# A change to a kernel

A Trainium2 kernel in raw Bass. Each change is traced through the code before it is run; then its result is given, and at the end why.

## The inputs

From the reference program:

~~~python
kernel_name = 'mk_xattn_seq_d4_seqx_r8_741e6a'
~~~

The reference program's inputs, by name, type and shape:

~~~text
x: float32 [8, 256, 256]
ctx_1024: float32 [8, 1601, 128]
pos_1xS: int32 [1, 256]
mask_BxS2_bk0: bool [8, 1601]
mask_BxS_ik0: int32 [8, 256]
L0_xattn_ln_q_g: float32 [256]
L0_xattn_ln_q_b: float32 [256]
L0_xattn_Wq: float32 [256, 1024]
L0_xattn_Wkv: float32 [128, 2048]
L0_xattn_Wo: float32 [1024, 256]
L0_xattn_attn_gate: float32 [1]
L0_xattn_ln_ff_g: float32 [256]
L0_xattn_ln_ff_b: float32 [256]
L0_xattn_W1: float32 [256, 1024]
L0_xattn_W2: float32 [1024, 256]
L0_xattn_ff_gate: float32 [1]
L1_xattn_ln_in_w: float32 [256]
L1_xattn_ln_post_attn_w: float32 [256]
L1_xattn_ln_post_cross_w: float32 [256]
L1_xattn_v_qkv: float32 [256, 768]
L1_xattn_l_qkv: float32 [256, 768]
L1_xattn_v_dense: float32 [256, 256]
L1_xattn_l_dense: float32 [256, 256]
L1_xattn_cq_w: float32 [256, 128]
L1_xattn_ckv_w: float32 [128, 256]
L1_xattn_cdense_w: float32 [128, 256]
L1_xattn_v_gate: float32 [256, 688]
L1_xattn_v_up: float32 [256, 688]
L1_xattn_v_down: float32 [688, 256]
L1_xattn_l_gate: float32 [256, 688]
L1_xattn_l_up: float32 [256, 688]
L1_xattn_l_down: float32 [688, 256]
L2_xattn_W_mem: float32 [256, 128]
L2_xattn_W_gate: float32 [256, 512]
L2_xattn_b_gate: float32 [256]
L2_xattn_norm_w: float32 [256]
L3_xattn_ln_q_g: float32 [256]
L3_xattn_ln_q_b: float32 [256]
L3_xattn_Wq: float32 [256, 1024]
L3_xattn_Wkv: float32 [128, 2048]
L3_xattn_Wo: float32 [1024, 256]
L3_xattn_attn_gate: float32 [1]
L3_xattn_ln_ff_g: float32 [256]
L3_xattn_ln_ff_b: float32 [256]
L3_xattn_W1: float32 [256, 1024]
L3_xattn_W2: float32 [1024, 256]
L3_xattn_ff_gate: float32 [1]
~~~

## The kernel

This version passes the check below. Parts that the changes do not touch are left out, as marked.

~~~python
# ... lines 1 to 3 stand in the diff
ALU = mybir.AluOpType
ACT = mybir.ActivationFunctionType
AX_X = mybir.AxisListType.X
AXES_XY = mybir.AxisListType.XY
F32 = mybir.dt.float32
I32 = mybir.dt.int32
U8 = mybir.dt.uint8
F32R = mybir.dt.float32r
P = 128
B = 8
Q = 256
D = 256
C = 128
S = 1601
NT = B * Q // P
KT = (S + P - 1) // P
SP = KT * P
# ... lines 21 to 25 left out
CHUNK = (S + 7) // 8 * 2
S_EVEN = 4 * CHUNK
SCORE_CHUNKS = [(c, min(BANK, S - c)) for c in range(0, S, BANK)]
EVEN_CHUNKS = [(c, CHUNK) for c in range(0, S_EVEN, CHUNK)]
TURN_GROUPS = [range(k, min(k + 4, KT)) for k in range(0, KT, 4)]
def by_bank(ps):
    return ps[:, :].rearrange("p (c k) -> p c k", k=BANK)[:, :, 0:CHUNK]
def by_chunk(sb):
    return sb[:, :].rearrange("p (c k) -> p c k", k=CHUNK)
# ... lines 35 to 44 left out
    def sb(self, name, shape, dt=F32):
        return self.ctx.enter_context(self.nc.sbuf_tensor(f"{self.name}_{name}", shape, dt))
    def ps(self, name, shape, dt=F32):
        return self.ctx.enter_context(self.nc.psum_tensor(f"{self.name}_{name}", shape, dt))
    def sem(self, name):
        self.sems.append(self.nc.alloc_semaphore(f"{self.name}_{name}"))
        return self.sems[-1]
    def block(self):
        return self.ctx.enter_context(self.nc.Block())
def load_phase(nc, st, io):
    with Phase(nc, "load") as ph:
# ... lines 56 to 70 left out
def tile_statistics(dve, st, j):
    return dve.bn_stats(st.stats[:, bass.ds(j, 1), :].squeeze(1), st.X[:, bass.ds(j, 1), :].squeeze(1))
def row_statistics(dve, chain, stats, rows, eps, rms, root_asked, root_taken):
    even, odd = stats[:, :, 1], stats[:, :, 4]
    chain(dve.tensor_tensor(rows[:, 2, :], even, odd, ALU.add))
    chain(dve.tensor_tensor(rows[:, 3, :], even, odd, ALU.subtract))
# ... lines 77 to 88 left out
class Chain:
    def __init__(self, eng, sem):
        self.eng, self.sem, self.count = eng, sem, 0
    def __call__(self, instruction):
        instruction.then_inc(self.sem, 1)
        self.count += 1
        self.wait()
    def add(self, n):
        self.count += n
    def wait(self):
        self.eng.wait_ge(self.sem, self.count)
class GatedWeights:
    def __init__(self, ph, st, io, name, heads, width, scale, gate):
        self.st, self.io, self.name, self.scale, self.gate = st, io, name, scale, gate
        self.wq = ph.sb("wq", [width, heads, D])
        self.wk = ph.sb("wk", [width, heads, C])
# ... lines 105 to 112 left out
    def load(self, sp):
        st, io, name = self.st, self.io, self.name
        sp.dma_start(self.wq[:, :, :], io[f"{name}_wq"]).then_inc(self.loaded, 16)
        sp.dma_start(self.wk[:, :, :], io[f"{name}_wk"]).then_inc(self.loaded, 16)
        sp.dma_start(self.g[:, 0:1], io[self.gate].to_broadcast([P, 1])).then_inc(self.wo_loaded, 16)
        sp.dma_start(st.Wo[:, :], io[f"{name}_wo"].rearrange("p t d -> p (t d)")).then_inc(self.wo_loaded, 16)
        sp.dma_start(st.Wv[:, :], io[f"{name}_wv"]).then_inc(self.wo_loaded, 16)
        sp.wait_ge(self.wo_loaded, 48)
    def tensor(self, pe):
        pe.wait_ge(self.loaded, 32)
        for n, (h0, f) in enumerate(self.groups):
            if n >= 4:
                pe.wait_ge(self.copied, n - 3)
            for i in range(4):
                ins = pe.matmul(self.prod[n % 4][:, i * C:(i + 1) * C], self.wq[:, h0 + i, f * P:(f + 1) * P],
                                self.wk[:, h0 + i, :], start=True, stop=True)
            ins.then_inc(self.made, 1)
    def scalar(self, act):
        for n, (h, f) in enumerate(self.groups):
            act.wait_ge(self.made, n + 1)
            act.activation(self.st.A[:, f, h * C:(h + 4) * C], self.prod[n % 4][:, :], ACT.Copy,
# ... lines 134 to 141 left out
class SplitWeights:
    def __init__(self, ph, st, io, make_pieces):
        self.io, self.pieces = io, make_pieces(ph, st)
        self.loaded = [ph.sem(f"piece{i}_loaded") for i in range(len(self.pieces))]
        self.hi_ready = ph.sem("hi_ready")
    def load(self, sp):
        for loaded, (inputs, staging, hi, lo) in zip(self.loaded, self.pieces):
            at = 0
            for name in inputs:
                source = self.io[name]
                source = source.rearrange("p a c -> p (a c)")
                sp.dma_start(staging[:, at:at + source.shape[1]], source).then_inc(loaded, 16)
                at += source.shape[1]
    def tensor(self, pe):
        pass
    def scalar(self, act):
        for loaded, (inputs, staging, hi, lo) in zip(self.loaded, self.pieces):
            act.wait_ge(loaded, 16 * len(inputs))
            act.activation(hi, staging, ACT.Copy).then_inc(self.hi_ready, 1)
    def gpsimd(self, pool):
        for i, (inputs, staging, hi, lo) in enumerate(self.pieces):
# ... lines 163 to 166 left out
def norm_phase(nc, st, io, name, kind, gain=None, shift=None, eps=0.0, beside=None, fresh=False):
    with Phase(nc, name) as ph:
# ... lines 169 to 233 left out
        def _(act):
# ... lines 235 to 244 left out
            with act.Fori(0, NT // 2) as i:
                for par in range(2):
                    j = 2 * i + par
                    act.wait_ge(turn_done, j + 3)
                    for f in range(2):
                        to = st.XT[:, f, bass.ts(j, P)]
                        src = turned[par][:, f * P:(f + 1) * P]
                        if kind == "ln":
                            ins = act.activation(to, src, ACT.Identity, scale=gs[:, 0, f:f + 1],
                                                 bias=gs[:, 1, f:f + 1])
# ... lines 255 to 259 left out
def memory_attention_phase(nc, st, io):
    with Phase(nc, "memory") as ph:
        ctxT = [ph.sb(f"ctxT{i}", [P, S_EVEN]) for i in range(2)]
# ... lines 263 to 276 left out
        ctx_loaded = [ph.sem(f"ctx_loaded{i}") for i in range(2)]
# ... lines 278 to 280 left out
        scored = ph.sem("scored")
# ... lines 282 to 303 left out
        def _(sp):
            def load(b, par):
                sp.dma_start(ctxT[par][:, :], io["ctxT"][bass.ds(b, 1), :, :].rearrange("a c s -> (a c) s")).then_inc(ctx_loaded[par], 16)
                sp.dma_start(ctx[par][:, :, :], io["ctx"][bass.ds(b, 1), :, :, :].rearrange("a p k c -> (a p) k c")).then_inc(ctx_loaded[par], 16)
# ... lines 308 to 318 left out
        def _(pe):
            pe.sem_inc(turned, 2 * NG)
            def scores(b, par, qt):
                pe.wait_ge(g_copied, b + 2)
                pe.wait_ge(maxed, 2 * b + qt + 1)
                for c, w in SCORE_CHUNKS:
                    ins = pe.matmul(ps_s[:, c:c + w], g_sb[par][:, qt * P:(qt + 1) * P], ctxT[par][:, c:c + w],
                                    start=True, stop=True)
                ins.then_inc(scored, 1)
            def make_g(b):
                pe.wait_ge(g_copied, b + 1)
                for f in range(2):
                    ins = pe.matmul(ps_g, st.A[:, f, 0:C], st.XT[:, f, bass.ts(b, Q)], start=(f == 0), stop=(f == 1))
# ... lines 332 to 354 left out
            def first():
                make_g(0)
                pe.wait_ge(ctx_loaded[0], 32)
                scores(0, 0, 0)
                make_g(1)
                scores(0, 0, 1)
                turn(0, 0, range(NG))
            def step(b, par, half, at_end):
                pe.wait_ge(ctx_loaded[par], 32 * (half + 1))
                scores(b, par, 0)
# ... lines 365 to 371 left out
                scores(b, par, 1)
                output(b - 1)
                turn(b, 0, range(NG))
            def last():
# ... lines 376 to 378 left out
            drive(pe, first, step, last)
        @block.vector
        def _(dve):
# ... lines 382 to 384 left out
            def rowmax(b, qt):
                dve.wait_ge(scored, 2 * b + qt + 1)
# ... lines 387 to 397 left out
            def finish(b, par):
# ... lines 399 to 403 left out
                for qt in range(2):
                    ins = dve.tensor_scalar(st.MC[:, bass.ds(2 * b + qt, 1), :].squeeze(1), ps_o[:, qt, :], inv[:, qt:qt + 1], None, ALU.mult)
# ... lines 406 to 417 left out
            def last():
                copy_turned(B - 1, 1, 1)
                finish(B - 1, 1)
            drive(dve, first, step, last)
        @block.scalar
        def _(act):
            act.sem_inc(g_copied, 1)
            act.sem_inc(turn_act, 1)
            def copy_g(b, par):
                act.wait_ge(g_made, b + 1)
                act.activation(g_sb[par][:, :], ps_g, ACT.Copy).then_inc(g_copied, 1)
            def exponential(b, par, qt):
                act.wait_ge(maxed, 2 * b + qt + 2)
                act.activation(probs[qt][:, :], probs[qt][:, :], ACT.Exp, scale=-1.0, bias=negmax[:, qt:qt + 1],
                               accum_out=rowsum[:, par, qt:qt + 1]).then_inc(exped, 1)
            def copy_turned(b, qt, par):
                for g in (0, 2):
                    tiles = TURN_GROUPS[g]
                    act.wait_ge(turned, NG * (2 * b + qt + 2) + g + 1)
                    act.activation(pT[par][:, tiles[0]:tiles[-1] + 1, qt * P:(qt + 1) * P],
                                   ps_t[0][:, :].rearrange("p (k q) -> p k q", q=P), ACT.Copy).then_inc(turn_act, 1)
            def copy_u(b):
                act.wait_ge(pv_done, b + 1)
                act.activation(u_sb[:, :], ps_u, ACT.Copy).then_inc(u_copied, 1)
# ... lines 442 to 455 left out
            def last():
                copy_turned(B - 1, 1, 1)
                copy_u(B - 1)
            drive(act, first, step, last)
def grouped_attention_phase(nc, st, io, name, heads, width):
    HG = P // width
    NJ = heads // HG
    J_ALL = B * NJ
    W = HG * Q
# ... lines 465 to 467 left out
    assert HG == 2 and NJ == 8 and V_PARTS == 7 and (NJ * KT) % 4 == 0
    FILLS_IN_LOOP = [{2: (0, 0), 5: (0, 1), 8: (0, 2)}, {8: (0, 6)}, {8: (1, 3)}, {}, {8: (2, 3)}, {}, {8: (3, 3)}, {}]
    FILLS_BEHIND = [[(0, 3), (0, 4), (0, 5)]] + [[(1 + j // 2, f) for f in ((4, 5, 6) if j % 2 else (0, 1, 2))]
                                                 for j in range(NJ - 2)] + [[]]
# ... lines 472 to 484 stand in the diff
        x_lo = ph.sb("x_lo", [P, 2, Q], F32R)
        a_hi = ph.sb("a_hi", [P, 2, HG * C], F32R)
        a_lo = ph.sb("a_lo", [P, 2, HG * C], F32R)
        wv_hi = [ph.sb(f"wv_hi{i}", [P, 2 * P], F32R) for i in range(2)]
        wv_lo = [ph.sb(f"wv_lo{i}", [P, 2 * P], F32R) for i in range(2)]
        g_hi = ph.sb("g_hi", [P, W], F32R)
        g_lo = ph.sb("g_lo", [P, W], F32R)
# ... lines 492 to 497 left out
        u_sb = ph.sb("u_sb", [P, Q])
        ps_s = [ph.ps(f"ps_s{i}", [P, BANK]) for i in range(4)]
        ps_x = ph.ps("ps_x", [P, BANK])
        ps_v = ph.ps("ps_v", [P, BANK])
        ps_u = ph.ps("ps_u", [P, BANK])
        ps_m = ph.ps("ps_m", [P, BANK])
# ... lines 504 to 510 stand in the diff
        a_ready = ph.sem("a_ready")
        wv_ready = ph.sem("wv_ready")
        ctx_hi_ready = ph.sem("ctx_hi_ready")
        ctx_ready = ph.sem("ctx_ready")
# ... lines 515 to 517 left out
        scored = ph.sem("scored")
        taken = ph.sem("taken")
# ... lines 520 to 526 left out
        v_made = ph.sem("v_made")
# ... lines 528 to 534 left out
        dve_passed = ph.sem("dve_passed")
        act_passed = ph.sem("act_passed")
        pool_passed = ph.sem("pool_passed")
        block = ph.block()
# ... lines 539 to 544 stand in the diff
            for b in range(1, B - 1):
                for j in range(NJ):
                    slot(b, j, False, False)
            for j in range(NJ):
# ... lines 549 to 576 stand in the diff
                pool.wait_ge(exped, NG * J + 1)
                pool.sem_inc(pool_passed, 1)
                if not (first and j < 2):
                    pool.wait_ge(sums_made, J - 1)
                pool.tensor_tensor(both, p[:, 0:0 + 2, :], p[:, 2:2 + 2, :], ALU.add).then_inc(added_up, 1)
                for n, k in enumerate(range(4, 12, 2)):
                    pool.wait_ge(added_up, ADDS * J + n + 1)
                    pool.sem_inc(pool_passed, 1)
# ... lines 585 to 587 left out
                pool.sem_inc(pool_passed, 1)
                pool.tensor_tensor(one, one, other, ALU.add).then_inc(added_up, 1)
                pool.wait_ge(added_up, ADDS * J + 6)
                pool.sem_inc(pool_passed, 1)
# ... lines 592 to 623 stand in the diff
                    if j == 0:
                        pe.wait_ge(x_ready, b + 1)
                for i in heads_of:
                    steps = [(a, x, f) for a, x in ((a_hi, x_hi), (a_hi, x_lo), (a_lo, x_hi)) for f in range(2)]
                    for n, (a, x, f) in enumerate(steps):
                        ins = pe.matmul(ps_m[:, i * Q:(i + 1) * Q], a[:, f, i * C:(i + 1) * C], x[:, f, :],
                                        start=(n == 0), stop=(n == len(steps) - 1))
                if heads_of[-1] == HG - 1:
                    ins.then_inc(g_made, 1)
            def make_v(b, fill):
                i, part = fill
                n = FILLS * b + FILL_ORDER.index(fill)
                if part == 0:
                    pe.wait_ge(wv_ready, NJ // 2 * b + i + 1)
                pe.wait_ge(v_taken, n)
                for k in range(2 * part, min(2 * part + 2, KT)):
# ... lines 640 to 648 stand in the diff
                for k in PV_RUNS[run]:
                    w = min(P, S - k * P)
                    for i in range(HG):
                        head = j % 2 * P + i * width
# ... lines 653 to 666 left out
            def take_sums(J, j):
                pe.wait_ge(added_up, ADDS * (J + 1))
                for i in range(HG):
# ... lines 670 to 678 left out
            def slot(b, j, first, last):
                J = NJ * b + j
                started = not (first and j == 0)
                finishing = not (first and j < 2)
                ending = last and j == NJ - 1
# ... lines 684 to 694 stand in the diff
                        make_v(b, fills_in_loop[k])
                fills = list(FILLS_BEHIND[j])
                if started:
                    pe.wait_ge(exped, NG * J)
                    pe.wait_ge(v_taken, FILLS * b + V_PARTS * ((j - 1) // 2 + 1))
# ... lines 700 to 712 left out
                if not ending:
                    if finishing and not ahead:
                        pe.wait_ge(x_added, J - 1)
                    make_g(b + (j + 1) // NJ, J + 1, (j + 1) % NJ, [i for i in range(HG) if i not in ahead])
# ... lines 717 to 740 left out
        def _(dve):
            def running_max(J, j, k):
                tile = probs[j % 2][:, k, :]
                dve.wait_ge(taken, KT * J + k + 1)
# ... lines 745 to 753 left out
            def shift(J, j, n):
                tiles = GROUPS[n]
                s = probs[j % 2][:, (tiles[0]):(tiles[-1]) + 1, :]
                count = len(tiles)
                if n == 0:
                    dve.wait_ge(m_ready, J + 1)
                dve.tensor_tensor(s, s, ps_x[:, :].unsqueeze(1).to_broadcast([P, count, W]), ALU.subtract).then_inc(shifted, 1)
# ... lines 761 to 771 stand in the diff
            def normalise(J):
                dve.wait_ge(inverted, J + 1)
                dve.tensor_tensor(u_sb[:, :], ps_u[:, 0:Q], inv_rows[:, :], ALU.mult).then_inc(u_ready, 1)
            def add(J, b):
                dve.wait_ge(out_made, J + 1)
                x = st.X[:, bass.ds(2 * b, 2), :]
# ... lines 778 to 783 left out
            def slot(b, j, first, last):
                J = NJ * b + j
                started = not (first and j == 0)
                finishing = not (first and j < 2)
                ending = last and j == NJ - 1
                for k in range(KT):
                    running_max(J, j, k)
# ... lines 791 to 799 stand in the diff
                shift(J, j, 1)
                shift(J, j, 2)
                if started:
                    invert(J - 1)
# ... lines 804 to 809 left out
            dve.tensor_scalar(bias[:, :].rearrange("p (b k) -> p b k", k=KT),
                              mask_in[:, :].bitcast(U8).rearrange("p (b k) -> p b k", k=16)[:, :, 0:KT],
                              MASKED, -MASKED, ALU.mult, ALU.add).then_inc(bias_made, 1)
            dve.wait_ge(bias_made, 1)
# ... lines 814 to 824 stand in the diff
            add(J - 2, B - 1)
            invert(J - 1)
            normalise(J - 1)
            add(J - 1, B - 1)
            take_statistics(J - 1, B - 1)
        @block.scalar
        def _(act):
# ... lines 832 to 838 stand in the diff
                act.activation(s, s, ACT.Exp).then_inc(exped, 1)
            def take_v(b, fill):
                i, part = fill
                tiles = min(2, KT - 2 * part)
                w = min(P, S - 2 * part * P)
                act.wait_ge(v_made, FILLS * b + FILL_ORDER.index(fill) + 1)
                act.activation(v_sb[i % 2][0:w, 2 * part:2 * part + tiles, :],
                               ps_v[0:w, 0:2 * P * tiles].rearrange("p (k c) -> p k c", c=2 * P),
                               ACT.Copy).then_inc(v_taken, 1)
# ... lines 848 to 856 stand in the diff
                ending = last and j == NJ - 1
                fills_in_loop = FILLS_IN_LOOP[j]
# ... lines 859 to 875 stand in the diff
                    g_high(J + 1)
                if FILLS_BEHIND[j]:
# ... lines 878 to 885 stand in the diff
    NP = heads // 2
    NJ = heads // HG
    P_ALL, J_ALL = B * NP, B * NJ
    PAD = P // HG
    VW = width + 1
    SCALE = width ** -0.5
    W = CHUNK
    ROWS = 80
    M0 = 96
    assert PAD == 4 * width and NP == 8 and len(EVEN_CHUNKS) == 4 and KT == 13 and len(TURN_GROUPS) == 4
    PIECES = [range(0, 4), range(4, 7), range(7, 10), range(10, KT)]
    PIECE_AT = [{2: 2, 6: 3}, {6: 0, 11: 1}]
# ... lines 898 to 900 left out
    with Phase(nc, name) as ph:
        flat_a = st.A[:, :, :].rearrange("p a c -> p (a c)")
        k_hi = flat_a[:, 0:S_EVEN].bitcast(F32R)
        k_lo = flat_a[:, S_EVEN:2 * S_EVEN].bitcast(F32R)
        ctx = st.Bw[:, 0:S_EVEN]
        v_cols = heads * VW + PAD - VW + 1
        v_sb = st.Bw[:, S_EVEN:S_EVEN + KT * v_cols].rearrange("p (k c) -> p k c", c=v_cols)
# ... lines 908 to 913 left out
        sums_of = ph.sb("sums_of", [P, HG])
# ... lines 915 to 918 left out
        kx = [ph.sb(f"kx{i}", [P, S_EVEN], F32R) for i in range(4)]
# ... lines 920 to 923 left out
        inv = ph.sb("inv", [P, 2, HG])
        inv_wide = ph.sb("inv_wide", [P, 2, HG, PAD])
# ... lines 926 to 931 left out
        ctx_loaded = ph.sem("ctx_loaded")
# ... lines 933 to 942 left out
        v_made = ph.sem("v_made")
        v_taken = ph.sem("v_taken")
        scored = ph.sem("scored")
# ... lines 946 to 961 left out
        act_passed = ph.sem("act_passed")
        pool_passed = ph.sem("pool_passed")
# ... lines 964 to 975 left out
        def _(sp):
            def load_context(b):
                sp.dma_start(ctx, io["ctxT"][bass.ds(b, 1), :, :].rearrange("a c s -> (a c) s")).then_inc(ctx_loaded, 16)
            def spread(p):
                src = slice(2 * width * p, 2 * width * (p + 1))
                for k_part, q_part, at in ((k_hi, q_hi, 0), (k_hi, q_lo, 16), (k_lo, q_hi, 32), (k_lo, q_lo, 64)):
                    rows = slice(at, at + 2 * width)
                    sp.dma_start(kx[p % 4][rows, :].bitcast(F32), k_part[src, :].bitcast(F32)).then_inc(k_spread[p % 4], 16)
                    sp.dma_start(q_mixed[p % 2][rows, :].bitcast(F32), q_part[src, :].bitcast(F32)).then_inc(q_spread[p % 2], 16)
            def slot(b, p, first, last):
                n = NP * b + p
                if p == 2 and not last:
                    sp.wait_ge(v_made, 4 * b + 4)
                    sp.sem_inc(sp_passed, 1)
                    load_context(b + 1)
                if last and p >= 4:
# ... lines 992 to 1019 left out
        def _(pool):
            def pick(b, p):
                n = NP * b + p
                pool.wait_ge(q_spread[p % 2], 64 * (NP // 2 * b + p // 2 + 1))
                pool.sem_inc(pool_passed, 1)
# ... lines 1025 to 1027 left out
            def slot(b, p, first, last):
                if last and p >= 4:
                    return
                pool.wait_ge(st_made, KT * (NP * b + p + 1))
                pool.sem_inc(pool_passed, 1)
# ... lines 1033 to 1048 left out
        def _(pe):
# ... lines 1050 to 1056 left out
            def make_v(g):
# ... lines 1058 to 1061 left out
                ins.then_inc(v_made, 1)
            def half_scores(n, p, hh):
# ... lines 1064 to 1068 left out
                ins.then_inc(scored, 1)
# ... lines 1070 to 1105 left out
            def slot(b, p, first, last):
# ... lines 1107 to 1115 left out
                for k in range(KT):
# ... lines 1117 to 1134 left out
                    if k in PIECE_AT[par] and (par or before):
                        piece = PIECE_AT[par][k]
                        if par:
                            pe.wait_ge(exped, KT * n + PIECES[piece][-1] + 1)
# ... lines 1139 to 1150 left out
                    if p < 2 and k in V_AT[p]:
                        if p == 0 and k == 8:
                            pe.wait_ge(m_ready, n + 2)
                            pe.wait_ge(ctx_loaded, 16 * b + 16)
# ... lines 1155 to 1160 left out
                    if making and (p, k) in K_AT:
                        i = K_AT[p, k]
                        if i == 0:
                            pe.wait_ge(ctx_loaded, 16 * b + 32)
# ... lines 1165 to 1182 left out
            pe.wait_ge(ctx_loaded, 16)
# ... lines 1184 to 1201 left out
        def _(dve):
            def half_max(n, p, hh):
                t, half = hh // 2, hh % 2
                dve.wait_ge(scored, 8 * n + hh + 1)
# ... lines 1206 to 1217 left out
            def q_low(b):
                dve.wait_ge(q_hi_ready, b + 1)
                dve.tensor_tensor(q_lo[:, :], ps_m[:, 0:Q], q_hi[:, :].bitcast(F32), ALU.subtract).then_inc(q_ready, 1)
            def k_low(b, i):
                c, w = EVEN_CHUNKS[i]
                dve.wait_ge(k_hi_ready, 4 * b + i + 1)
                dve.tensor_tensor(k_lo[:, c:c + w], ps_m[:, 0:w], k_hi[:, c:c + w].bitcast(F32), ALU.subtract).then_inc(k_ready, 1)
            def invert(J):
                dve.wait_ge(sums_made, J + 1)
                dve.reciprocal(inv[:, :, :].rearrange("p t i -> p (t i)"), ps_u[:, Q:Q + 2 * HG]).then_inc(inverse_made, 1)
                dve.wait_ge(inverse_made, J + 1)
                dve.tensor_copy(inv_wide[:, :, :, :].rearrange("p t i c -> p (t i) c"),
                                inv[:, :, :].rearrange("p t i -> p (t i)").unsqueeze(2).to_broadcast([P, 2 * HG, PAD])).then_inc(inverted, 1)
# ... lines 1231 to 1290 left out
        def _(act):
            def q_high(b):
                act.wait_ge(q_made, b + 1)
                act.activation(q_hi[:, :], ps_m[:, 0:Q], ACT.Copy).then_inc(q_hi_ready, 1)
            def k_high(b, i):
                c, w = EVEN_CHUNKS[i]
                act.wait_ge(k_made, 4 * b + i + 1)
                act.activation(k_hi[:, c:c + w], ps_m[:, 0:w], ACT.Copy).then_inc(k_hi_ready, 1)
            def take_v(b, g):
                tiles = TURN_GROUPS[g]
                w = min(P, S - tiles[0] * P)
                act.wait_ge(v_made, 4 * b + g + 1)
                act.activation(v_sb[0:w, tiles[0]:tiles[-1] + 1, 0:heads * VW].rearrange("p k (h n) -> p k h n", n=VW)[:, :, :, 0:width],
                               ps_m[0:w, 0:P * len(tiles)].rearrange("p (k h n) -> p k h n", h=heads, n=width),
                               ACT.Copy).then_inc(v_taken, 1)
            def exponential(n, p, k):
                w = min(P, S - k * P)
                act.wait_ge(st_made, KT * n + k + 1)
                act.sem_inc(act_passed, 1)
                act.activation(probsT[p % 2][0:w, k, :], ps_st[(KT * p + k) % 2][0:w, :], ACT.Exp, scale=SCALE).then_inc(exped, 1)
            def take_u(J):
                act.wait_ge(pv_done, 4 * J + 4)
                act.activation(u_raw[:, :], ps_u[:, 0:Q], ACT.Copy).then_inc(u_raw_ready, 1)
            def slot(b, p, first, last):
# ... lines 1315 to 1318 left out
                for k in range(KT):
                    if not par and before:
                        if k == 0:
                            act.wait_ge(pv_done, 4 * J - 2)
                            act.sem_inc(act_passed, 1)
                        if k == 7:
                            act.wait_ge(pv_done, 4 * J - 1)
                            act.sem_inc(act_passed, 1)
                        if k == 10:
                            act.wait_ge(pv_done, 4 * J)
                            act.sem_inc(act_passed, 1)
                    if par and before and k == 0:
                        act.wait_ge(pv_done, 4 * J)
                        act.sem_inc(act_passed, 1)
# ... lines 1333 to 1339 left out
                    if making and p == 4:
                        if k == 6:
                            act.wait_ge(k_spread[3], 64 * (NP // 4 * b + 2))
                            act.sem_inc(act_passed, 1)
                            act.wait_ge(q_spread[1], 64 * (NP // 2 * b + 4))
                            act.sem_inc(act_passed, 1)
# ... lines 1346 to 1357 left out
def mlp_phase(nc, st, io, name, gate):
    F = 4 * D
    FT = F // P
    TC = BANK
    NC = B * Q // TC
    (w1_hi, w1_lo), (w2_hi, w2_lo) = st.mlp_weights
    with Phase(nc, name) as ph:
        g = ph.sb("g", [P, 2])
        x_hi = [ph.sb(f"x_hi{i}", [P, 2, TC], F32R) for i in range(2)]
        x_lo = [ph.sb(f"x_lo{i}", [P, 2, TC], F32R) for i in range(2)]
# ... lines 1368 to 1375 left out
        x_ready = ph.sem("x_ready")
# ... lines 1377 to 1382 left out
        pool_passed = ph.sem("pool_passed")
# ... lines 1384 to 1391 left out
        def _(pool):
            with pool.Fori(0, NC // 2) as i:
                for par in range(2):
                    c = 2 * i + par
                    src = st.XT[:, :, bass.ts(c, TC)]
                    pool.wait_ge(gelu_done, FT * (2 * i) + 2)
                    pool.sem_inc(pool_passed, 1)
                    pool.tensor_copy(x_hi[par][:, :, :], src).then_inc(x_hi_ready, 1)
                    pool.wait_ge(x_hi_ready, c + 1)
                    pool.sem_inc(pool_passed, 1)
                    pool.tensor_tensor(x_lo[par][:, :, :], src, x_hi[par][:, :, :].bitcast(F32), ALU.subtract).then_inc(x_ready, 1)
        @block.tensor
        def _(pe):
# ... lines 1405 to 1408 left out
            with pe.Fori(0, NC // 2) as i:
                for par in range(2):
                    c = 2 * i + par
                    pe.wait_ge(x_ready, c + 1)
# ... lines 1413 to 1443 left out
        def _(dve):
# ... lines 1445 to 1447 left out
            with dve.Fori(0, NC // 2) as i:
                for par in range(2):
                    for t in range(FT):
# ... lines 1451 to 1454 left out
                        dve.tensor_tensor(hid_lo[par][:, t, :], hid[t % 2][:, :], hid_hi[par][:, t, :].bitcast(F32),
                                          ALU.subtract).then_inc(hid_ready, 1)
# ... lines 1457 to 1510 left out
def self_attention_phase(nc, st, io):
    H, W = 16, 16
    with Phase(nc, "self") as ph:
# ... lines 1514 to 1539 left out
        v_made = ph.sem("v_made")
# ... lines 1541 to 1546 left out
        scored = ph.sem("scored")
# ... lines 1548 to 1559 left out
        pool_passed = ph.sem("pool_passed")
# ... lines 1561 to 1568 left out
        def _(pe):
# ... lines 1570 to 1578 left out
            def project_v(b):
# ... lines 1580 to 1584 left out
                ins.then_inc(v_made, 1)
# ... lines 1586 to 1591 left out
            def batch(b, at_end):
                n0 = b * H
                for h in range(H + 2):
                    if h < H:
# ... lines 1596 to 1603 left out
                        pe.matmul(s[:, P:3 * P], qm[:, h, P:2 * P], kT[:, f, :], start=True, stop=True)\
                            .then_inc(scored, 1)
# ... lines 1606 to 1659 left out
        def _(dve):
# ... lines 1661 to 1663 left out
            def pick(to, src, b, sem, seen):
# ... lines 1665 to 1668 left out
                dve.tensor_tensor(to[:, 1, :, :], src, to[:, 0, :, :], ALU.subtract).then_inc(sem, 1)
# ... lines 1670 to 1693 left out
            def batch(b, at_end, at_start=False):
                n0 = b * H
                k0 = 7 + 8 * b
                for h in range(H):
# ... lines 1698 to 1700 left out
                    dve.wait_ge(scored, n + 1)
# ... lines 1702 to 1712 left out
                    if h == 5 and not at_end:
                        dve.wait_ge(v_made, b + 1)
# ... lines 1715 to 1739 left out
        def _(act):
            act.sem_inc(exped, 4)
            act.sem_inc(pT_ready, 2)
            def copy_projections(b):
                act.wait_ge(v_made, b + 1)
                act.activation(v_sb[:, :, :], ps_v[:, :, :], ACT.Copy).then_inc(v_ready, 1)
                for t in range(2):
# ... lines 1747 to 1749 left out
                    act.activation(kT[:, :, t * P:(t + 1) * P],
                                   ps_t[t][:, 2 * P:4 * P].rearrange("p (f q) -> p f q", f=2),
                                   ACT.Copy).then_inc(qkT_ready, 1)
            def batch(b, at_end):
                n0 = b * H
                for h in range(H + 1):
                    if h < H:
                        n = n0 + h
                        p = h % 2
                        for t in range(2):
# ... lines 1760 to 1762 left out
                            act.activation(probs[:, p, cols], neg[:, p, cols], ACT.Exp, scale=-1.0,
                                           bias=negmax[:, p, t:t + 1],
                                           accum_out=rowsum[:, t, h:h + 1]).then_inc(exped, 1)
                    if h >= 1:
# ... lines 1767 to 1770 left out
                        act.activation(pT[:, p, :], ps_t[p][:, 0:3 * P], ACT.Copy).then_inc(pT_ready, 1)
# ... lines 1772 to 1778 left out
        def _(pool):
            with pool.Fori(0, B) as b:
                pool.wait_ge(qkT_ready, 2 * b + 2)
                pool.sem_inc(pool_passed, 1)
# ... lines 1783 to 1785 left out
def expert_mlp_phase(nc, st, io):
    FT = (EXPERT_F + P - 1) // P
    TC = Q
# ... lines 1789 to 1791 left out
    with Phase(nc, "experts") as ph:
        lm = ph.sb("lm", [P, B * Q])
        x_hi = ph.sb("x_hi", [P, 2, TC], F32R)
        x_lo = ph.sb("x_lo", [P, 2, TC], F32R)
# ... lines 1796 to 1815 left out
        pool_passed = ph.sem("pool_passed")
# ... lines 1817 to 1825 left out
        def _(pool):
            def chunk(c, par, first):
                src = st.XT[:, :, bass.ts(c, TC)]
                if not first:
                    pool.wait_ge(z_ready, 8 * c)
                pool.sem_inc(pool_passed, 1)
                pool.tensor_copy(x_hi[:, :, :], src).then_inc(x_split, 1)
                pool.wait_ge(x_split, 2 * c + 1)
                pool.sem_inc(pool_passed, 1)
                pool.tensor_tensor(x_lo[:, :, :], src, x_hi[:, :, :].bitcast(F32), ALU.subtract).then_inc(x_split, 1)
# ... lines 1836 to 1838 left out
                pool.sem_inc(pool_passed, 1)
# ... lines 1840 to 1895 left out
        def _(dve):
            def chunk(c, par, first):
                tokens = bass.ts(c, TC)
                for t in range(FT):
# ... lines 1900 to 1908 left out
                    dve.tensor_tensor(h_lo[i][:, :], hid[i][:, :], h_hi[i][:, :].bitcast(F32), ALU.subtract).then_inc(steps, 1)
# ... lines 1910 to 1936 left out
def gate_phase(nc, st, io):
    with Phase(nc, "gate") as ph:
        wg = ph.sb("wg", [P, 4, D])
        bias = ph.sb("bias", [P, D])
# ... lines 1941 to 1954 left out
        pool_passed = ph.sem("pool_passed")
# ... lines 1956 to 1965 left out
        def _(sp):
            sp.dma_start(wg[:, :, :], io["L2_gateT"]).then_inc(loaded, 16)
            sp.dma_start(bias[:, :], io["L2_gate_b"].to_broadcast([P, D])).then_inc(loaded, 16)
            sp.dma_start(norm_w[:, :], io["L2_norm_w"].to_broadcast([P, D])).then_inc(loaded, 16)
        @block.gpsimd
        def _(pool):
            pool.wait_ge(loaded, 48)
            with pool.Fori(0, NT // 2) as i:
                for par in range(2):
                    j = 2 * i + par
                    pool.wait_ge(turned, j + 1)
                    pool.sem_inc(pool_passed, 1)
                    pool.tensor_copy(mc[par][:, :], st.MC[:, bass.ds(j, 1), :].squeeze(1)).then_inc(mc_ready, 1)
                    pool.wait_ge(z_made, j + 1)
                    pool.sem_inc(pool_passed, 1)
                    pool.tensor_copy(zT[par][:, 0:2, :], st.XT[:, :, bass.ts(j, P)]).then_inc(hs_ready, 1)
# ... lines 1982 to 2004 left out
        def _(act):
            act.sem_inc(zT_ready, 2)
            with act.Fori(0, NT // 2) as i:
                for par in range(2):
# ... lines 2009 to 2011 left out
                    act.activation(zT[par][:, 2:4, :], ps_t[par][:, 0:2 * P].rearrange("p (f q) -> p f q", f=2),
                                   ACT.Copy).then_inc(zT_ready, 1)
# ... lines 2014 to 2020 left out
        def _(dve):
# ... lines 2022 to 2024 left out
            with dve.Fori(0, NT // 2) as i:
                for par in range(2):
                    dve.wait_ge(fused, 2 * i + par + 1)
                    dve.wait_ge(z_made, 2 * i + par + 3)
                    dve.tensor_tensor(g[par][:, :], ps_z[par][:, :], bias[:, :], ALU.add).then_inc(summed, 1)
                for par in range(2):
# ... lines 2031 to 2035 left out
                    dve.tensor_tensor(st.X[:, bass.ds(j, 1), :].squeeze(1), g[par][:, :],
                                      st.X[:, bass.ds(j, 1), :].squeeze(1), ALU.add).then_inc(fused, 1)
# ... lines 2038 to 2052 left out
        def sb(name, shape):
            return ctx.enter_context(nc.sbuf_tensor(name, shape, F32))
        st.vm = sb("vm", [P, B, Q])
        st.rope = sb("rope", [P, 2, 24])
        st.head_rows = sb("head_rows", [P, 8])
# ... lines 2058 to 2063 left out
        st.expert_weights = [[ctx.enter_context(nc.sbuf_tensor(f"{n}_{part}", shape, F32R)) for part in ("hi", "lo")]
                             for n, shape in shapes.items()]
# ... lines 2066 to 2077 left out
        st.mlp_weights = [[ctx.enter_context(nc.sbuf_tensor(f"{n}_{w}_{part}", shape, F32R)) for part in ("hi", "lo")]
                          for w, shape in shapes.items()]
# ... lines 2080 to 2090 left out
        def sb(name, shape):
            return ctx.enter_context(nc.sbuf_tensor(name, shape, F32))
        st = State()
        st.ident = sb("ident", [P, P])
        st.X = sb("X", [P, NT, D])
        st.stats = sb("stats", [P, NT, 6])
        st.XT = sb("XT", [P, 2, B * Q])
        st.A = sb("A", [P, 2, 16 * C])
        st.Bw = sb("Bw", [P, 16 * D])
        st.Wv, st.Wo = st.Bw[:, 0:8 * P], st.Bw[:, 8 * P:8 * P + 8 * D]
# ... lines 2101 to 2125 left out
def layout(inputs):
# ... lines 2127 to 2133 left out
    def halves(v):
# ... lines 2135 to 2208 left out
    io = {k: nc.dram_tensor(f"in_{k}", v.shape, mybir.dt.from_np(v.dtype), kind="ExternalInput").ap()
          for k, v in arrays.items()}
# ... lines 2211 to 2214 left out
~~~

## The check

Each version is built for the chip and then run in the instruction-level simulator with its race detector on. The run must end, and the outputs must be finite and agree with the reference within bounds. A version can fail by a data race, a semaphore race, a deadlock, NaN or inf, wrong values, a read of memory that it has not written, or a refusal by the build. The simulator fills memory that was never written with NaN and refuses most reads of bytes that still belong to an earlier tile.

## Change 1, to the kernel above

~~~diff
--- before.py
+++ after.py
@@ -1,3 +1,4 @@
+import itertools
 from contextlib import ExitStack
 import concourse.bass as bass
 from concourse import mybir
@@ -472,13 +473,12 @@
     FILL_ORDER = [f for j in range(NJ) for f in list(FILLS_IN_LOOP[j].values()) + FILLS_BEHIND[j]]
     assert FILL_ORDER == [(i, f) for i in range(NJ // 2) for f in range(V_PARTS)]
     with Phase(nc, name) as ph:
-        ctx_in = ph.sb("ctx_in", [P, S_EVEN])
-        ctx_hi = ph.sb("ctx_hi", [P, KT * P], F32R)
-        ctx_lo = ph.sb("ctx_lo", [P, KT * P], F32R)
+        ctx_in = [ph.sb(f"ctx_in{i}", [P, CHUNK]) for i in range(2)]
+        ctx_hi = [ph.sb(f"ctx_hi{i}", [P, KT * P], F32R) for i in range(2)]
+        ctx_lo = [ph.sb(f"ctx_lo{i}", [P, KT * P], F32R) for i in range(2)]
         mask_in = ph.sb("mask_in", [P, B * 4], I32)
         pads = ph.sb("pads", [P, KT])
         bias = ph.sb("bias", [P, B * KT])
-        bias_now = ph.sb("bias_now", [P, KT])
         ones = ph.sb("ones", [P, width])
         ident_r = ph.sb("ident_r", [P, P], F32R)
         x_hi = ph.sb("x_hi", [P, 2, Q], F32R)
@@ -504,7 +504,6 @@
         ctx_loaded = ph.sem("ctx_loaded")
         masks_loaded = ph.sem("masks_loaded")
         bias_made = ph.sem("bias_made")
-        bias_ready = ph.sem("bias_ready")
         consts_ready = ph.sem("consts_ready")
         halves = ph.sem("halves")
         x_ready = ph.sem("x_ready")
@@ -539,6 +538,16 @@
         NG = len(GROUPS)
         FILLS = NJ // 2 * V_PARTS
         ADDS = 7
+        PIECES = len(EVEN_CHUNKS)
+        PIECE_IN = {2: 0, 3: 1, 4: 2, 5: 3}
+        def raw(b, piece):
+            return ctx_in[piece % 2][:, :]
+        def hi_part(b, piece):
+            c, w = EVEN_CHUNKS[piece]
+            return ctx_hi[b % 2][:, c:c + w]
+        def lo_part(b, piece):
+            c, w = EVEN_CHUNKS[piece]
+            return ctx_lo[b % 2][:, c:c + w]
         def drive(eng, slot):
             for j in range(NJ):
                 slot(0, j, True, False)
@@ -549,28 +558,39 @@
                 slot(B - 1, j, False, True)
         @block.sync
         def _(sp):
-            def load(b):
-                sp.dma_start(ctx_in[:, :], io["ctxT"][bass.ds(b, 1), :, :].rearrange("a c s -> (a c) s")).then_inc(ctx_loaded, 16)
-            load(0)
+            def load(b, piece):
+                c, w = EVEN_CHUNKS[piece]
+                sp.dma_start(raw(b, piece), io["ctxT"][b:b + 1, :, c:c + w].rearrange("a c s -> (a c) s")).then_inc(ctx_loaded, 16)
+            load(0, 0)
+            load(0, 1)
             sp.dma_start(mask_in[:, :], io["mask"]).then_inc(masks_loaded, 16)
             sp.dma_start(pads[:, :], io["pads"]).then_inc(masks_loaded, 16)
-            for b in range(1, B):
-                sp.wait_ge(ctx_ready, b)
-                load(b)
+            for n in range(2, PIECES * B):
+                sp.wait_ge(ctx_ready, n - 1)
+                load(n // PIECES, n % PIECES)
         @block.gpsimd
         def _(pool):
-            SPLITS = 1 + NJ + NJ // 2
-            def split(hi, lo, src, ready, done):
+            splits = itertools.count(1)
+            def split(hi, lo, src, ready):
                 pool.tensor_copy(hi, src).then_inc(halves, 1)
-                pool.wait_ge(halves, done)
+                pool.wait_ge(halves, next(splits))
                 pool.sem_inc(pool_passed, 1)
                 pool.tensor_tensor(lo, src, hi.bitcast(F32), ALU.subtract).then_inc(ready, 1)
-            def split_x(b, done):
-                split(x_hi[:, :, :], x_lo[:, :, :], st.XT[:, :, bass.ts(b, Q)], x_ready, done)
-            def split_a(j, done):
-                split(a_hi[:, :, :], a_lo[:, :, :], st.A[:, :, j * HG * C:(j + 1) * HG * C], a_ready, done)
-            def split_wv(i, done):
-                split(wv_hi[i % 2][:, :], wv_lo[i % 2][:, :], st.Wv[:, 2 * i * P:(2 * i + 2) * P], wv_ready, done)
+            def split_x(b):
+                split(x_hi[:, :, :], x_lo[:, :, :], st.XT[:, :, bass.ts(b, Q)], x_ready)
+            def split_a(j):
+                split(a_hi[:, :, :], a_lo[:, :, :], st.A[:, :, j * HG * C:(j + 1) * HG * C], a_ready)
+            def split_wv(i):
+                split(wv_hi[i % 2][:, :], wv_lo[i % 2][:, :], st.Wv[:, 2 * i * P:(2 * i + 2) * P], wv_ready)
+            def split_context(b, piece):
+                if piece == 0 and b > 1:
+                    pool.wait_ge(scored, KT * NJ * (b - 1))
+                    pool.sem_inc(pool_passed, 1)
+                    pool.wait_ge(v_made, FILLS * (b - 1))
+                    pool.sem_inc(pool_passed, 1)
+                pool.wait_ge(ctx_loaded, 16 * (PIECES * b + piece + 1))
+                pool.sem_inc(pool_passed, 1)
+                split(hi_part(b, piece), lo_part(b, piece), raw(b, piece), ctx_ready)
             def add_up(J, j, first):
                 p = probs[j % 2]
                 both, one, other = sums[j % 2][:, :, :], sums[j % 2][:, 0, :], sums[j % 2][:, 1, :]
@@ -592,32 +612,32 @@
                 pool.tensor_tensor(one, one, p[:, KT - 1, :], ALU.add).then_inc(added_up, 1)
             def slot(b, j, first, last):
                 J = NJ * b + j
-                done = SPLITS * b + 5 + j + (j + 1) // 2 + (j == NJ - 1)
                 if not (last and j == NJ - 1):
                     pool.wait_ge(g_made, J + 2)
                     pool.sem_inc(pool_passed, 1)
                 if j == NJ - 2 and not last:
-                    split_x(b + 1, done)
-                    done = done + 1
+                    split_x(b + 1)
                 if not (last and j >= NJ - 2):
-                    split_a((j + 2) % NJ, done)
+                    split_a((j + 2) % NJ)
                 if j % 2 == 0 and not (last and j == NJ - 2):
-                    split_wv((j // 2 + 1) % (NJ // 2), done + 1)
+                    split_wv((j // 2 + 1) % (NJ // 2))
+                if j in PIECE_IN and not last:
+                    split_context(b + 1, PIECE_IN[j])
                 add_up(J, j, first)
-            split_x(0, 1)
-            split_a(0, 2)
-            split_wv(0, 3)
+            split_x(0)
+            split_a(0)
+            split_wv(0)
             pool.wait_ge(g_made, 1)
-            split_a(1, 4)
+            split_a(1)
             drive(pool, slot)
         @block.tensor
         def _(pe):
-            def scores(j, k):
+            def scores(b, j, k):
                 keys = slice(k * P, (k + 1) * P)
                 out = ps_s[(KT * j + k) % 4][:, :]
-                pe.matmul(out, ctx_hi[:, keys], g_hi[:, :], start=True, stop=False)
-                pe.matmul(out, ctx_hi[:, keys], g_lo[:, :], start=False, stop=False)
-                pe.matmul(out, ctx_lo[:, keys], g_hi[:, :], start=False, stop=True).then_inc(scored, 1)
+                pe.matmul(out, ctx_hi[b % 2][:, keys], g_hi[:, :], start=True, stop=False)
+                pe.matmul(out, ctx_hi[b % 2][:, keys], g_lo[:, :], start=False, stop=False)
+                pe.matmul(out, ctx_lo[b % 2][:, keys], g_hi[:, :], start=False, stop=True).then_inc(scored, 1)
             def make_g(b, J, j, heads_of):
                 if heads_of[0] == 0:
                     pe.wait_ge(a_ready, J + 1)
@@ -640,9 +660,9 @@
                     w = min(P, S - k * P)
                     out = ps_v[0:w, (k % 2) * 2 * P:(k % 2 + 1) * 2 * P]
                     c = slice(k * P, k * P + w)
-                    pe.matmul(out, ctx_hi[:, c], wv_hi[i % 2][:, :], start=True, stop=False)
-                    pe.matmul(out, ctx_hi[:, c], wv_lo[i % 2][:, :], start=False, stop=False)
-                    ins = pe.matmul(out, ctx_lo[:, c], wv_hi[i % 2][:, :], start=False, stop=True)
+                    pe.matmul(out, ctx_hi[b % 2][:, c], wv_hi[i % 2][:, :], start=True, stop=False)
+                    pe.matmul(out, ctx_hi[b % 2][:, c], wv_lo[i % 2][:, :], start=False, stop=False)
+                    ins = pe.matmul(out, ctx_lo[b % 2][:, c], wv_hi[i % 2][:, :], start=False, stop=True)
                 ins.then_inc(v_made, 1)
             def pv(j, run):
                 v = v_sb[j // 2 % 2]
@@ -684,11 +704,11 @@
                 fills_in_loop = FILLS_IN_LOOP[j]
                 pe.wait_ge(g_ready, J + 1)
                 if j == 0:
-                    pe.wait_ge(ctx_ready, b + 1)
+                    pe.wait_ge(ctx_ready, PIECES * (b + 1))
                 for k in range(KT):
                     if k % 2 == 0 and (started or k > 2):
                         pe.wait_ge(taken, KT * J + (k - 2 if k < KT - 1 else k - 3))
-                    scores(j, k)
+                    scores(b, j, k)
                     if k == 4 and finishing:
                         output(J - 2, (j - 2) % NJ)
                     if k in fills_in_loop:
@@ -761,11 +781,9 @@
             def g_low(J):
                 dve.wait_ge(g_hi_ready, J + 1)
                 dve.tensor_tensor(g_lo[:, :], ps_m[:, :], g_hi[:, :].bitcast(F32), ALU.subtract).then_inc(g_ready, 1)
-            def context_low(b):
-                dve.wait_ge(ctx_hi_ready, b + 1)
-                dve.tensor_tensor(ctx_lo[:, 0:S_EVEN], ctx_in[:, :], ctx_hi[:, 0:S_EVEN].bitcast(F32), ALU.subtract).then_inc(ctx_ready, 1)
-            def place_bias(b):
-                dve.tensor_copy(bias_now[:, :], bias[:, bass.ds(KT * b, KT)]).then_inc(bias_ready, 1)
+            def first_context_low(piece):
+                dve.wait_ge(ctx_hi_ready, piece + 1)
+                dve.tensor_tensor(lo_part(0, piece), raw(0, piece), hi_part(0, piece).bitcast(F32), ALU.subtract).then_inc(ctx_ready, 1)
             def invert(J):
                 dve.wait_ge(sums_made, J + 1)
                 dve.reciprocal(inv_rows[:, :], ps_m[:, 0:Q]).then_inc(inverted, 1)
@@ -791,9 +809,6 @@
                 if finishing:
                     add(J - 2, b if j >= 2 else b - 1)
                 highest(J)
-                if j == NJ - 1 and not last:
-                    context_low(b + 1)
-                    place_bias(b + 1)
                 shift(J, j, 0)
                 if not ending:
                     g_low(J + 1)
@@ -814,11 +829,11 @@
             dve.tensor_tensor(bias[:, :].rearrange("p (b k) -> p b k", k=KT),
                               bias[:, :].rearrange("p (b k) -> p b k", k=KT),
                               pads[:, :].unsqueeze(1).to_broadcast([P, B, KT]), ALU.add).then_inc(bias_made, 1)
-            dve.memset(ctx_hi[:, S_EVEN:].bitcast(F32), 0.0)
-            dve.memset(ctx_lo[:, S_EVEN:].bitcast(F32), 0.0)
-            dve.wait_ge(bias_made, 2)
-            place_bias(0)
-            context_low(0)
+            for i in range(2):
+                dve.memset(ctx_hi[i][:, S_EVEN:].bitcast(F32), 0.0)
+                dve.memset(ctx_lo[i][:, S_EVEN:].bitcast(F32), 0.0)
+            for piece in range(PIECES):
+                first_context_low(piece)
             g_low(0)
             drive(dve, slot)
             J = J_ALL
@@ -832,7 +847,7 @@
             def take_scores(b, J, j, k):
                 act.wait_ge(scored, KT * J + k + 1)
                 act.activation(probs[j % 2][:, k, :], ps_s[(KT * j + k) % 4][:, :], ACT.Identity,
-                               bias=bias_now[:, k:k + 1]).then_inc(taken, 1)
+                               bias=bias[:, KT * b + k:KT * b + k + 1]).then_inc(taken, 1)
             def exponential(J, j, n):
                 s = probs[j % 2][:, (GROUPS[n][0]):(GROUPS[n][-1]) + 1, :]
                 act.wait_ge(shifted, NG * J + n + 1)
@@ -848,9 +863,9 @@
             def g_high(J):
                 act.wait_ge(g_made, J + 1)
                 act.activation(g_hi[:, :], ps_m[:, :], ACT.Copy).then_inc(g_hi_ready, 1)
-            def context_high(b):
-                act.wait_ge(ctx_loaded, 16 * b + 16)
-                act.activation(ctx_hi[:, 0:S_EVEN], ctx_in[:, :], ACT.Copy).then_inc(ctx_hi_ready, 1)
+            def first_context_high(piece):
+                act.wait_ge(ctx_loaded, 16 * (piece + 1))
+                act.activation(hi_part(0, piece), raw(0, piece), ACT.Copy).then_inc(ctx_hi_ready, 1)
             def slot(b, j, first, last):
                 J = NJ * b + j
                 finishing = not (first and j < 2)
@@ -859,17 +874,12 @@
                 if finishing:
                     act.wait_ge(added_up, ADDS * (J - 1))
                     act.sem_inc(act_passed, 1)
-                if j == 0:
-                    act.wait_ge(bias_ready, b + 1)
-                    act.sem_inc(act_passed, 1)
                 for k in range(KT):
                     take_scores(b, J, j, k)
                     if k == 2 and j > 0 and FILLS_BEHIND[j - 1]:
                         take_v(b, FILLS_BEHIND[j - 1][2])
                     if k in fills_in_loop:
                         take_v(b, fills_in_loop[k])
-                if j == NJ - 1 and not last:
-                    context_high(b + 1)
                 if FILLS_BEHIND[j]:
                     take_v(b, FILLS_BEHIND[j][0])
                 if not ending:
@@ -878,8 +888,11 @@
                     take_v(b, FILLS_BEHIND[j][1])
                 for n in range(NG):
                     exponential(J, j, n)
-            context_high(0)
+            for piece in range(PIECES):
+                first_context_high(piece)
             g_high(0)
+            act.wait_ge(bias_made, 2)
+            act.sem_inc(act_passed, 1)
             drive(act, slot)
 def narrow_attention_phase(nc, st, io, name, heads, width):
     HG = 4
~~~

### Trace

1. The hunks, in order.
   - Import: `itertools` is added.
   - Buffers: `ctx_in` becomes two tiles `[P, CHUNK]`. `ctx_hi` and `ctx_lo` become two tiles each of `[P, KT * P]`. `bias_now` goes.
   - Semaphores: `bias_ready` goes. `ctx_loaded` stays one semaphore.
   - Helpers: `PIECES`, `PIECE_IN`, `raw`, `hi_part`, `lo_part`.
   - SP: 32 piece loads, throttled by `ctx_ready`.
   - Pool: the count of `halves` comes from an iterator, and `split_context` is added in slots j = 2 to 5.
   - PE: operands take `b % 2`, and the wait at j = 0 becomes `PIECES * (b + 1)`.
   - DVE: `context_low` and `place_bias` go; the pad memsets are doubled; `first_context_low` runs four pieces.
   - ACT: it reads `bias` directly; `context_high` is replaced by `first_context_high` for batch 0, and a wait on `bias_made` is added.

2. Shapes. `CHUNK = (1601 + 7) // 8 * 2` = 402, `S_EVEN` = 1608, and `EVEN_CHUNKS` starts at 0, 402, 804 and 1206. `KT * P` = 1664, so pieces cover columns 0 to 1607 and the memsets cover 1608 to 1663. Every column that PE reads has a writer in both tiles. The last bias column is 13 * 7 + 12 = 103, inside the 104 of `bias`.

3. Space. `ctx_in` falls from 6432 to 3216 bytes per partition, `ctx_hi` and `ctx_lo` rise by 6656 each, and `bias_now` frees 52. Growth is 10044 bytes. The sizes of `probs`, `v_sb` and `sums` are left out, so the total cannot be formed and no refusal is argued from it.

4. Are the staging slots reused safely? `load` n waits `sp.wait_ge(ctx_ready, n - 1)`, so pieces 0 to n - 2 are finished, including piece n - 2 in the same slot. For n = 2 that is piece 0, whose DVE subtraction followed ACT's copy through `ctx_hi_ready`. For n = 6 it is piece 4, where Pool's subtraction follows its copy through `halves`. For n = 31 it is piece 29. Each increment of `ctx_ready` sits on the last reader of the slot, which closes the overwrite question.

5. Do the waits on `ctx_loaded` identify the piece that they are for? SP issues `load(0, 0)` and `load(0, 1)` back to back, with no wait between them, and both carry `.then_inc(ctx_loaded, 16)`. ACT then runs `act.wait_ge(ctx_loaded, 16 * (piece + 1))`, which for piece 0 is 16. At that moment up to 32 increments are coming from two transfers.

6. Could queue order on SP make 16 mean piece 0? The Trainium skill's DMA page says that a DMA's engines finish independently, each posting its own part of the 16, and that completion is not FIFO per issuing engine. With 128 partitions on both sides, k is 16. Eight engines finished with both transfers give 8 + 8 = 16 while the other eight engines' share of piece 0 is missing. The same page warns of exactly this for two DMAs in flight on one semaphore, and asks for one semaphore per in-flight slot. So the wait for 16 can be met by increments of either load.

7. Does some other line order the two loads before ACT's first copy? ACT starts with `first_context_high(0)`, whose only wait is that one. SP's first wait, `ctx_ready >= 1`, comes after both loads and both mask loads. DVE's `first_context_low(0)` waits on `ctx_hi_ready`, downstream of ACT. Nothing printed separates the pair.

8. Does the ambiguity persist? `load(0, 2)` is issued at `ctx_ready >= 1`, when piece 0 is done but nothing says that ACT has passed its wait for piece 1 at 32. Pieces 1 and 2 can both be in flight there. In the loop, Pool waits for 16 * 5 = 80 for piece 4, while `load` 5 needs only `ctx_ready >= 4`, already true after batch 0. Both 4 and 5 are in flight long before slot 2, so in practice they have landed, but the wait itself does not order them. For the last piece, n = 31, the wait is 512, the sum of all loads, and is unambiguous.

9. The earlier form had one load per `ctx_ready` step: `load(b)` followed `sp.wait_ge(ctx_ready, b)`, so 16 * b + 16 had only one source outstanding. The throttle of n - 1 instead of n is what lets two in.

10. Context tile reuse. `split_context(b + 1, 0)` for b = 1 waits `scored >= 104` and `v_made >= 28`, all of batch 0's scores and fills, before tile 0 is rewritten. At the last such call, argument 7, they are 624 and 168, batches 0 to 5; batch 6 uses tile 0 while tile 1 is written. Argument 1 needs no wait because tile 1 is fresh but for its tail memset, in disjoint columns.

11. Can Pool's increments of `ctx_ready` mix with DVE's four? Pool reaches slot (0, 2) after `g_made >= 4`. PE needs `ctx_ready >= 4` in slot (0, 0) before it gets on to the later products, so DVE's four come first.

12. `halves` values. The prologue uses 1, 2, 3, 4 for `split_x(0)`, `split_a(0)`, `split_wv(0)`, `split_a(1)`. Slot (0, 0) uses 5 and 6, slot 1 uses 7, slot 2 uses 8, 9 and then 10 for the context piece. Unrolled Python calls take these in program order, so each wait names its own copy.

13. Deadlock. SP's wait for 1 depends on ACT and DVE, which need only `load(0, 0)` and the masks, both issued before it. Loads 4 and 5 need 3 and 4 from DVE, and load 6 needs Pool's piece 4. PE at batch 1 wants 8, given by Pool in slots 2 to 5 of batch 0. No cycle shows.

14. Bias. The removed `bias_ready` waits ordered `bias_now`. ACT now has `act.wait_ge(bias_made, 2)` before `drive`, after the second addition into `bias`, and no printed line writes it later. DVE's removed wait for 2 guarded `place_bias`, which is gone.

15. Operand rules. Pool's copy and subtraction touch SBUF only, with the F32R and bitcast form that `split_x` already uses. The sliced DRAM source has contiguous 1608-byte rows and a unit leading axis.

16. Weighing. Tile reuse, counts, bias and progress close on named lines; the space total stays open. The fault met first is at the start of the phase: two loads in flight feed one `ctx_loaded`, and ACT's wait for 16 can be met by a mixture. A stale read of `ctx_in[0]` would be its consequence, but the wait is the root. The forecast is a semaphore race; the doubt is whether the detector treats same-queue DMA increments as whole and ordered.

Verdict before the run: it fails with a semaphore race (chance of passing: 20 in 100).

### Result

The version failed with a semaphore race.

~~~text
SemaphoreRace: Activation (I-15386) waits for semaphore $100 L0_attn_ctx_loaded >= 16, which can be met by SP (I-345) (incremented it to 16) and also by SP (I-346) (incremented it to 32): on hardware the wait may pass after either.
~~~

## Trying a fix

Steps 5 to 7 found it: `SP (I-345)` and `SP (I-346)` are `load(0, 0)` and `load(0, 1)`, and the Activation wait `>= 16` is ACT's for piece 0. Each staging slot needs its own semaphore, which also mends Pool's waits from step 8.

~~~diff
--- before.py
+++ after.py
@@ -502,5 +502,5 @@
         ps_u = ph.ps("ps_u", [P, BANK])
         ps_m = ph.ps("ps_m", [P, BANK])
-        ctx_loaded = ph.sem("ctx_loaded")
+        ctx_loaded = [ph.sem(f"ctx_loaded{i}") for i in range(2)]
         masks_loaded = ph.sem("masks_loaded")
         bias_made = ph.sem("bias_made")
@@ -561,5 +561,5 @@
             def load(b, piece):
                 c, w = EVEN_CHUNKS[piece]
-                sp.dma_start(raw(b, piece), io["ctxT"][b:b + 1, :, c:c + w].rearrange("a c s -> (a c) s")).then_inc(ctx_loaded, 16)
+                sp.dma_start(raw(b, piece), io["ctxT"][b:b + 1, :, c:c + w].rearrange("a c s -> (a c) s")).then_inc(ctx_loaded[piece % 2], 16)
             load(0, 0)
             load(0, 1)
@@ -589,5 +589,5 @@
                     pool.wait_ge(v_made, FILLS * (b - 1))
                     pool.sem_inc(pool_passed, 1)
-                pool.wait_ge(ctx_loaded, 16 * (PIECES * b + piece + 1))
+                pool.wait_ge(ctx_loaded[piece % 2], 16 * ((PIECES * b + piece) // 2 + 1))
                 pool.sem_inc(pool_passed, 1)
                 split(hi_part(b, piece), lo_part(b, piece), raw(b, piece), ctx_ready)
@@ -865,5 +865,5 @@
                 act.activation(g_hi[:, :], ps_m[:, :], ACT.Copy).then_inc(g_hi_ready, 1)
             def first_context_high(piece):
-                act.wait_ge(ctx_loaded, 16 * (piece + 1))
+                act.wait_ge(ctx_loaded[piece % 2], 16 * (piece // 2 + 1))
                 act.activation(hi_part(0, piece), raw(0, piece), ACT.Copy).then_inc(ctx_hi_ready, 1)
             def slot(b, j, first, last):
~~~

Load n + 2 increments the same semaphore as load n, but SP issues it only at `ctx_ready >= n + 1`, after piece n's wait and both reads. ACT's counts are 16, 16, 32, 32; Pool's run from 48 to 256 on each semaphore. The added semaphore replaces the removed `bias_ready`, and no SBUF space is added. Another fault behind the first, likely in the ordering of tile or bias reuse, remains possible, but the printed waits cover those paths. Chance of passing: 90 in 100.

The patched version passed the check.

The run confirms that one semaphore per staging slot removes the race and that the recounted waits still let every engine finish; the patched version was not run on a chip. The patch cures the fault and adds no order beyond the change's own: two loads can still be in flight, and no part of the change is given up. The recount of Pool's waits, which the message did not name, was not tested alone.

## Why change 1 failed

The Trainium skill's DMA page states the deciding rule: two DMAs in flight on one semaphore can fill each other's count, so each in-flight slot needs its own. Before the change `sp.wait_ge(ctx_ready, b)` stood before `load(b)`, so only one transfer on `ctx_loaded` was outstanding.

A run on a chip could read wrong data (not run): by the page, eight engines done with each load make 16 while part of `ctx_in[0]` is stale.

The trace in hindsight. The forecast was right. Steps 5 to 7 decided it, and they hold. The recount agrees: 10044 bytes of growth, 104 and 28 at argument 2, 624 and 168 at argument 7, `halves` 1 to 10, and 80 and 512 for pieces 4 and 31. Step 3 left the space total open because lines are left out. The run of the patched version settles it, since the build accepted these tiles. Step 16's doubt, whether increments of one queue count as ordered, is settled too: the checker does not treat them so. The trace named no second fault, and the patched version keeps the tile reuse, counts and bias wait that steps 4 and 10 to 14 closed.

To carry over. When one load is cut into pieces so that two DMAs can be in flight, check that each in-flight buffer has its own semaphore, with every wait recounted per buffer, or that each wait counts all loads that can be in flight on its semaphore; issue order on one queue does not make 16 mean the first piece.
